# A change to a kernel

A Trainium2 kernel in raw Bass. Each change is traced through the code before it is run; then its result is given, and at the end why.

## The inputs

From the reference program:

~~~python
kernel_name = 'mk_perceiver_d4_seqx_r8_a6d029'
~~~

The reference program's inputs, by name, type and shape:

~~~text
x: float32 [32, 32, 128]
ctx_1024: float32 [32, 257, 128]
fside_Bx16xSxS2_0: float32 [32, 16, 32, 257]
mask_BxS2_bk1: bool [32, 257]
L0_xattn_Wk: float32 [128, 128]
L0_xattn_Wv: float32 [128, 128]
L0_xattn_bv: float32 [128]
L0_xattn_Wq: float32 [128, 128]
L0_xattn_bq: float32 [128]
L0_xattn_Wo: float32 [128, 128]
L0_xattn_bo: float32 [128]
L0_attn_Wq: float32 [128, 128]
L0_attn_Wk: float32 [128, 128]
L0_attn_Wv: float32 [128, 128]
L0_attn_Wg: float32 [128, 128]
L0_attn_Wo: float32 [128, 128]
L0_attn_gamma: float32 [128]
L0_attn_beta: float32 [128]
L0_ffn_Wg: float32 [128, 8]
L0_ffn_Ws1: float32 [128, 256]
L0_ffn_Ws3: float32 [128, 256]
L0_ffn_Ws2: float32 [256, 128]
L0_ffn_We1: float32 [8, 128, 256]
L0_ffn_We3: float32 [8, 128, 256]
L0_ffn_We2: float32 [8, 256, 128]
L1_xattn_Wq: float32 [128, 1024]
L1_xattn_Wkv: float32 [128, 2048]
L1_xattn_Wo: float32 [1024, 128]
L1_xattn_bo: float32 [128]
L1_attn_wq: float32 [128, 128]
L1_attn_wk: float32 [32, 128]
L1_attn_wv: float32 [32, 128]
L1_attn_wo: float32 [128, 128]
L1_ffn_gate_w: float32 [128, 4]
L1_ffn_gate_b: float32 [4]
L1_ffn_dp_w1: float32 [128, 64]
L1_ffn_dp_b1: float32 [64]
L1_ffn_dp_w2: float32 [64, 1]
L1_ffn_dp_b2: float32 [1]
L1_ffn_ew1: float32 [4, 128, 256]
L1_ffn_eb1: float32 [4, 256]
L1_ffn_ew2: float32 [4, 256, 128]
L1_ffn_eb2: float32 [4, 128]
L2_xattn_Wq: float32 [128, 128]
L2_xattn_Wk: float32 [128, 128]
L2_xattn_Wv: float32 [128, 128]
L2_xattn_Wo: float32 [128, 128]
L2_xattn_W1: float32 [512, 128]
L2_xattn_b1: float32 [512]
L2_xattn_W2: float32 [128, 512]
L2_xattn_b2: float32 [128]
L2_xattn_g1: float32 [128]
L2_xattn_be1: float32 [128]
L2_xattn_g2: float32 [128]
L2_xattn_be2: float32 [128]
L2_attn_Wq: float32 [128, 128]
L2_attn_bq: float32 [128]
L2_attn_Wk: float32 [128, 128]
L2_attn_bk: float32 [128]
L2_attn_Wv: float32 [128, 128]
L2_attn_bv: float32 [128]
L2_attn_Wo: float32 [128, 128]
L2_attn_bo: float32 [128]
L2_attn_rel_bias: float32 [32, 16]
L2_attn_W1: float32 [128, 128]
L2_attn_b1: float32 [128]
L2_attn_W2: float32 [128, 128]
L2_attn_b2: float32 [128]
L2_ffn_Wg: float32 [4, 128, 4]
L2_ffn_bg: float32 [4, 4]
L2_ffn_W1: float32 [4, 128, 512]
L2_ffn_b1: float32 [4, 512]
L2_ffn_W2: float32 [4, 512, 128]
L2_ffn_b2: float32 [4, 128]
L3_xattn_Wq: float32 [128, 128]
L3_xattn_bq: float32 [128]
L3_xattn_Wk: float32 [128, 128]
L3_xattn_bk: float32 [128]
L3_xattn_Wv: float32 [128, 128]
L3_xattn_bv: float32 [128]
L3_xattn_Wo: float32 [128, 128]
L3_xattn_bo: float32 [128]
L3_attn_W_qkv: float32 [384, 128]
L3_attn_W_proj: float32 [128, 128]
L3_attn_b_proj: float32 [128]
L3_attn_ln_gamma: float32 [128]
L3_attn_ln_beta: float32 [128]
L3_attn_spatial_centers: float32 [128, 2]
L3_ffn_U1: float32 [128, 32]
L3_ffn_V1: float32 [32, 512]
L3_ffn_b1: float32 [512]
L3_ffn_U2: float32 [512, 32]
L3_ffn_V2: float32 [32, 128]
L3_ffn_b2: float32 [128]
~~~

## The kernel

This version passes the check below. Parts that the changes do not touch are left out, as marked.

~~~python
from contextlib import ExitStack
import concourse.bass as bass
from concourse import mybir
F32 = mybir.dt.float32
I32 = mybir.dt.int32
ALU = mybir.AluOpType
ACT = mybir.ActivationFunctionType
AX = mybir.AxisListType.X
P = 128
B = 32
S = 32
NT = B * S // P
TOK = B * S
KEYS = 257
KPAD = 260
H = 16
HG = 4
DK = 8
FQ = P + 1
DH1 = 64
UNIT = 256
# ... lines 22 to 57 left out
class Tally:
    def __init__(self, eng):
        self.eng, self.n = eng, {}
        self.i, self.per, self.start = None, {}, {}
# ... lines 62 to 64 left out
    def up(self, name, k=1):
        self.n[name] = self.n.get(name, 0) + k
        return self.value(name)
    def loop(self, trips, per, body):
        self.start = dict(self.n)
        with self.eng.Fori(0, trips, 1) as i:
            self.i, self.per = i, per
            body(i)
            self.i, self.per = None, {}
        rise = {k: v - self.start.get(k, 0) for k, v in self.n.items() if v != self.start.get(k, 0)}
        assert rise == per, f"{self.eng.engine}: {rise}"
        for k, v in rise.items():
            self.n[k] = self.start.get(k, 0) + trips * v
# ... lines 78 to 81 left out
def perceiver(nc, ctxT, ctxN, fside, mask, wpack, wrows, l1x_w, units, relb, x_in, out):
    ctx = ExitStack()
    with ctx:
# ... lines 85 to 88 left out
        X = sb("X", [P, NT, P])
        XN = sb("XN", [P, NT, P])
        XNT = sb("XNT", [P, TOK])
        Y = sb("Y", [P, NT, P])
        Z = sb("Z", [P, NT, P])
        ZT = sb("ZT", [P, TOK])
        OT = sb("OT", [P, TOK])
        ACC = sb("ACC", [P, NT, P])
        ACCB = sb("ACCB", [P, NT, P])
        CTX = sb("CTX", [P, 2, 2592])
        WB = sb("WB", [P, 2, WCOLS])
        ST = sb("ST", [P, NT, 6])
        MV = sb("MV", [P, NT, 2])
        SD = sb("SD", [P, 2, NT])
        SM = sb("SM", [P, 1200])
        AR = sb("AR", [P, 18432])
        MK = sb("MK", [P, 3, B], I32)
        PS = ctx.enter_context(nc.psum_tensor("PS", [P, 8, 512], F32))
        PSF = PS[:, :, :].rearrange("p b n -> p (b n)")
        def w(name):
            a, n = SPANS[name]
            return W[:, a:a + n]
        def row(name):
            return RB[:, ROWS.index(name), :]
        def rows_t(name, nt=NT):
            return row(name).unsqueeze(1).broadcast_to([P, nt, P])
# ... lines 115 to 117 left out
        def ar(a, n):
            return AR[:, a:a + n]
        ident = w("ident")
        names = """act_ran dve_ran pool_ran
# ... lines 122 to 126 left out
            l0s_q_ready l0s_staged l0s_scores l0s_max l0s_exp l0s_pt l0s_pt_taken l0s_u l0s_u_taken
            l0a_mm l0a_act l0a_gate l0a_qk l0a_ksum
            gate_mm gate_hidden gate_entropy gate_shift gate_act expert_weights
            up_ready act_half h_ready down_ready down_used
            y_w_ready y_w_taken yq_ready yq_taken ys_ready yclip yexp yu_ready yu_taken yt_ready yt_taken
# ... lines 132 to 138 stand in the diff
        block = ctx.enter_context(nc.Block())
        l0_cT = [CTX[:, q, 0:4 * KPAD].rearrange("p (j k) -> p j k", j=4) for q in range(2)]
        l0_cn = [CTX[:, q, 1040:1040 + 8 * FQ].rearrange("p (j c f) -> p j c f", j=4, c=2) for q in range(2)]
        l0_cl = [CTX[0:1, q, 2072:2072 + 4 * FQ].rearrange("p (j f) -> p j f", j=4) for q in range(2)]
# ... lines 143 to 145 left out
        l0_p = [ar(2304 + KEYS * q, KEYS) for q in range(2)]
# ... lines 147 to 150 left out
        l0_neg = [SM[:, 0 + q:1 + q] for q in range(2)]
        l0_sum = [SM[:, 2 + q:3 + q] for q in range(2)]
        c_buf = lambda k, a, n: CTX[:, k // 2, 1296 * (k % 2) + a:1296 * (k % 2) + a + n]
        c_T = [c_buf(k, 0, KPAD) for k in range(4)]
        c_N = [c_buf(k, KPAD, 2 * FQ).rearrange("p (c f) -> p c f", c=2) for k in range(4)]
        c_F = [c_buf(k, KPAD, HG * KEYS).rearrange("p (g k) -> p g k", g=HG) for k in range(4)]
# ... lines 157 to 166 left out
        y_hi = ar(17924, 3 * B).rearrange("p (c b) -> p c b", c=3)
        y_r = SM[:, 8:12]
        y_at = lambda h: 8 * (h % 2) + h // 2
        x_q = ar(0, TOK)
        x_qb = [ar(1024 + 512 * q, 512) for q in range(2)]
        x_k = [ar(2048 + 257 * q, 257) for q in range(2)]
        x_v = [ar(2564 + 256 * k, 256).rearrange("p (c n) -> p c n", c=2) for k in range(4)]
        x_p = [ar(4100 + 1028 * q, 1028).rearrange("p (g k) -> p g k", g=HG) for q in range(2)]
# ... lines 175 to 188 stand in the diff
        c_q = ar(6144, 1024)
        c_vt = ar(7168, 1024)
        c_p = [ar(8192 + 2048 * half, 2048) for half in range(2)]
        c_pt = [ar(12288 + 2048 * half, 2048) for half in range(2)]
        c_sum = [ar(16384 + 512 * half, 512) for half in range(2)]
        c_red = [SM[:, 64:128], SM[:, 520:584]]
# ... lines 195 to 200 left out
        def to_tokens(u):
            return ZT[:, 64 * u:64 * u + 64], OT[DK * u:DK * u + DK, :].rearrange("i (c x) -> i c x", c=H)
# ... lines 203 to 208 left out
        f_w = SM[:, 128:200].rearrange("p (t e) -> p t e", t=NT)
        g_l = SM[:, 200:264]
        g_e = SM[:, 264:328]
        g_m = SM[:, 328:336]
        g_k = SM[:, 336:344]
        g_rank = SM[:, 344:408]
# ... lines 215 to 223 left out
        def _(sp):
# ... lines 225 to 228 left out
            sp.dma_start(c_last, ctxN[:, 2 * P:KEYS, 0:P].rearrange("b j f -> b (j f)"))\
                .then_inc(sig["last_landed"], 16)
# ... lines 231 to 262 left out
            def l0_load(s, q):
# ... lines 264 to 266 left out
                src = ctxT[bass.ds(s * 4, 4), :, :].rearrange("j p k -> p j k")
                sp.dma_start(l0_cT[q], src).then_inc(sig[f"ctx_landed{q}"], 16)
# ... lines 269 to 271 left out
                for c in range(2):
                    src = ctxN[bass.ds(s * 4, 4), c * P:(c + 1) * P, :].rearrange("j p f -> p j f")
                    sp.dma_start(l0_cn[q][:, :, c, :], src).then_inc(d, 16)
                src = ctxN[bass.ds(s * 4, 4), 2 * P:KEYS, :].rearrange("j p f -> p j f")
                sp.dma_start(l0_cl[q], src).then_inc(d, 16)
# ... lines 277 to 279 left out
            def l1_load(b, k, free):
# ... lines 281 to 283 left out
                sp.dma_start(c_T[k], ctxT[bass.ds(b, 1), :, :].rearrange("j p k -> (j p) k")).then_inc(d, 16)
                src = ctxN[bass.ds(b, 1), 0:2 * P, :].rearrange("j (c p) f -> (j p) c f", c=2)
# ... lines 286 to 297 left out
            def x_load(b, k, free, with_bias):
# ... lines 299 to 303 left out
                if with_bias:
                    src = fside[bass.ds(b, 1), :, :].rearrange("j (g p) k -> (j p) g k", g=HG)
# ... lines 306 to 331 left out
        def _(pe):
# ... lines 333 to 357 left out
                def up(q, hh, first=False):
                    if hh == 0:
                        pe.wait_ge(sig[f"unit_landed{q}"], seen.up(f"unit_landed{q}", 16))
                    for c in range(2):
                        if not first:
                            pe.wait_ge(sig["h_ready"], seen.up("h_ready"))
                        m = pe.matmul(bank(2 * c), WB[:, q, 128 * c:128 * c + 128],
                                      src[:, 512 * hh:512 * hh + 512], start=True, stop=True)
                        if gated:
                            m = pe.matmul(bank(2 * c + 1), WB[:, q, UNIT + 128 * c:UNIT + 128 * c + 128],
                                          src[:, 512 * hh:512 * hh + 512], start=True, stop=True)
                        m.then_inc(sig["up_ready"], 1)
# ... lines 370 to 386 left out
                def body(i):
                    up(1, 1)
                    down(1, 0)
                    up(0, 0)
                    down(1, 1)
                    up(0, 1)
                    down(0, 0)
                    up(1, 0)
                    down(0, 1)
# ... lines 396 to 603 left out
            def self_attention(q, k, v, o):
# ... lines 605 to 612 left out
                project(OT, w(o))
# ... lines 614 to 623 left out
            pe.wait_ge(sig["gate_hidden"], seen.up("gate_hidden"))
            for t in range(NT):
                m = pe.matmul(PS[:, 7, t:t + 1], g_h[0:64, P * t:P * t + P], w("l1f_dp2")[0:64, :],
                              start=True, stop=True)
            m.then_inc(sig["gate_mm"], 1)
# ... lines 629 to 706 stand in the diff
            cross("l2x_k", "l2x_v", True)
            project(OT, w("l2x_o"))
            turn(Z, "stream_ready")
            ff("l2x", ZT)
# ... lines 711 to 721 left out
            project(OT, w("l2a_w2"))
            def moe_round(r):
                turn(XN) if r == 0 else turn(ACC, None)
                src = XNT if r == 0 else ZT
                def gates():
                    for t in range(NT):
                        m = pe.matmul(PS[:, 6, 4 * t:4 * t + 4], src[:, P * t:P * t + P],
                                      w("l2f_gate")[:, 4 * r:4 * r + 4], start=True, stop=True)
                    m.then_inc(sig["gate_mm"], 1)
                ff("l2f", src, gates)
# ... lines 732 to 746 left out
        def _(act):
            seen = Tally(act)
            def f(o, i, fn=ACT.Identity, **k):
                return act.activation(o, i, fn, **k)
            def prepare(fn):
                f(SM[:, 592:593], ident[:, 0:1], fn).then_inc(sig["act_ran"], 1)
# ... lines 753 to 760 left out
            def turned(dst):
                for hh in range(2):
                    act.wait_ge(sig["turned"], seen.up("turned"))
                    act.copy(dst[:, 512 * hh:512 * hh + 512], PS[:, hh, :]).then_inc(sig["turned_taken"], 1)
                    act.wait_ge(sig["turned_taken"], seen.up("turned_taken"))
            def ff(layer, gates=None):
                gated, fn, _ = LAYERS_FF[layer]
                nu = FF_UNITS[layer][1]
                def half(q, hh, landed=False):
# ... lines 770 to 777 left out
                    for c in range(2):
# ... lines 779 to 781 left out
                        f(f_h[hh][:, c, :], PS[:, 2 * c, :], fn,
                                 bias=WB[:, q, 3 * UNIT + c:3 * UNIT + c + 1]).then_inc(sig["h_ready"], 1)
# ... lines 784 to 789 left out
                if trips > 0:
                    def body(i):
                        for q in (1, 0):
                            for hh in range(2):
                                half(q, hh)
                    per = {"up_ready": 8, "act_half": 8, "h_ready": 8} if gated else \
# ... lines 796 to 845 left out
            def weight_products(m_out):
                dst, scale = ((y_A, float(DH1) ** -0.5), (y_M, 1.0))[m_out]
                for k in range(4):
                    act.wait_ge(sig["y_w_ready"], seen.up("y_w_ready"))
                    f(dst[:, 4 * k:4 * k + 4, :], PS[:, 2 + k, :].rearrange("p (h n) -> p h n", h=4),
                      scale=scale).then_inc(sig["y_w_taken"], 1)
# ... lines 852 to 872 left out
            def y_exp(k, first):
# ... lines 874 to 877 left out
                f(y_P[q], y_C[:, 0:2, :], ACT.Exp).then_inc(sig["act_ran"], 1)
                act.wait_ge(sig["act_ran"], seen.up("act_ran"))
                f(y_P_last[q][0:1, :], y_C[0:1, 2, :], ACT.Exp).then_inc(sig["yexp"], 1)
                act.wait_ge(sig["yexp"], seen.up("yexp"))
            def y_t(k, first):
# ... lines 883 to 885 left out
                act.copy(y_V[:, :, k, :], PS[:, 6, :].rearrange("p (h n) -> p h n", h=H)).then_inc(sig["yt_taken"], 1)
# ... lines 887 to 911 left out
            def core(pairs=False):
                for half in range(2):
                    act.wait_ge(sig["c_shift"], seen.up("c_shift"))
                    f(c_p[half], c_p[half], ACT.Exp).then_inc(sig["c_exp"], 1)
# ... lines 916 to 918 left out
                for half in range(2):
                    act.wait_ge(sig["c_pv"], seen.up("c_pv"))
                    f(c_sum[half].rearrange("p (n q) -> p n q", n=16), heads(half)[:, :, 0, :],
                      scale=w("mask4")[:, 0:1]).then_inc(sig["c_first_head"], 1)
                    act.wait_ge(sig["c_first_head"], seen.up("c_first_head"))
                for half in range(2):
# ... lines 925 to 929 left out
                    else:
                        for b in range(4):
                            dst = OT[:, :].rearrange("p (c m b r) -> p b m r c", c=H, m=8, b=4)
                            src = c_sum[half].rearrange("p (b t r c) -> p b t r c", b=4, t=4, r=2)
                            ins = act.copy(dst[:, b, 4 * half:4 * half + 4], src[:, b])
                            name = "c_out" if b == 3 else "act_ran"
                            ins.then_inc(sig[name], 1)
                            act.wait_ge(sig[name], seen.up(name))
            def self_attention(scale, second_norm=False):
                norm_std(None if second_norm else ACT.Exp)
                turned(XNT[:, :])
                act.wait_ge(sig["lin_ready"], seen.up("lin_ready"))
                f(c_q, PSF[:, 1024:2048], scale=scale).then_inc(sig["qkv_taken"], 1)
                act.wait_ge(sig["qkv_taken"], seen.up("qkv_taken"))
                act.copy(c_k, PSF[:, 2048:3072]).then_inc(sig["qkv_taken"], 1)
                act.wait_ge(sig["qkv_taken"], seen.up("qkv_taken"))
                act.copy(c_vt, PSF[:, 3072:4096]).then_inc(sig["qkv_taken"], 1)
                act.wait_ge(sig["qkv_taken"], seen.up("qkv_taken"))
                if second_norm:
                    norm_std(ACT.Exp)
                core()
            self_attention(float(DK) ** -0.5)
            norm_std(ACT.Exp)
            turned(XNT[:, :])
            act.wait_ge(sig["gate_mm"], seen.up("gate_mm"))
            f(g_h[0:64, :], PSF[0:64, 1024:2048], ACT.Relu, bias=col("l1f_dpb1")[0:64, :])\
# ... lines 956 to 958 left out
            f(g_z[:, 2, :], g_z[:, 1, :], ACT.Exp, scale=-1.0).then_inc(sig["gate_act"], 1)
            act.wait_ge(sig["gate_act"], seen.up("gate_act"))
            f(g_z[:, 3, :], g_z[:, 2, :], ACT.Ln, bias=SM[:, 500:501]).then_inc(sig["gate_act"], 1)
            act.wait_ge(sig["gate_act"], seen.up("gate_act"))
            act.wait_ge(sig["gate_shift"], seen.up("gate_shift"))
            f(g_e[:, 0:32], g_e[:, 0:32], ACT.Exp).then_inc(sig["gate_act"], 1)
# ... lines 965 to 1004 stand in the diff
            norm_std(LAYERS_FF["l2x"][1])
            turned(ZT[:, :])
            ff("l2x")
            norm_std()
            norm_std(ACT.Exp)
            turned(XNT[:, :])
            act.wait_ge(sig["lin_ready"], seen.up("lin_ready"))
            for k, c in enumerate("qkv"):
                f(c_tokens.rearrange("p (u k x) -> p k u x", u=H, k=3)[:, k],
                  PSF[:, TOK + TOK * k:2 * TOK + TOK * k].rearrange("p (u x) -> p u x", u=H), bias=col("l2a_b" + c))\
# ... lines 1015 to 1019 left out
            for k, dst in enumerate((c_q, c_k, c_v)):
                ins = act.copy(dst.rearrange("p (m c) -> p m c", c=H),
                               c_pairs.rearrange("p (c k m) -> p k m c", c=H, k=3)[:, k])
                name = "pair_ready" if k == 2 else "qkv_taken"
                ins.then_inc(sig[name], 1)
                act.wait_ge(sig[name], seen.up(name))
            act.wait_ge(sig["pair_turned"], seen.up("pair_turned"))
            act.copy(c_vt, PSF[:, 2048:3072]).then_inc(sig["qkv_taken"], 1)
# ... lines 1028 to 1034 left out
            f(OT[:, :], PSF[:, 1024:2048], bias=col("l2a_b1")).then_inc(sig["lin_taken"], 1)
# ... lines 1036 to 1038 left out
            def gate_exp():
                act.wait_ge(sig["gate_shift"], seen.up("gate_shift"))
                f(g_e[:, 0:32], g_e[:, 0:32], ACT.Exp).then_inc(sig["gate_act"], 1)
# ... lines 1042 to 1054 left out
            act.copy(f_pt, PSF[:, 3072:4096]).then_inc(sig["lin_taken"], 1)
# ... lines 1056 to 1059 left out
        def _(dve):
            seen = Tally(dve)
            def tt(o, a, b, op):
                return dve.tensor_tensor(o, a, b, op)
            def stats(src, tiles):
                for t in tiles:
                    dve.bn_stats(ST[:, t, :], src[:, t, :]).then_inc(sig["dve_ran"], 1)
                    seen.up("dve_ran")
                dve.wait_ge(sig["dve_ran"], seen.up("dve_ran", 0))
            def layernorm(src, dst, eps, signal=True, stats_done=False):
# ... lines 1070 to 1079 left out
                dve.reciprocal(SD[:, 1, :], SD[:, 1, :]).then_inc(sig["dve_ran"], 1)
                dve.wait_ge(sig["dve_ran"], seen.up("dve_ran"))
                for t in range(NT):
                    ins = dve.tensor_scalar(dst[:, t, :], src[:, t, :], MV[:, t, 0:1], SD[:, 1, t:t + 1],
                                            ALU.subtract, ALU.mult)
                    name = "norm_ready" if signal else "dve_ran"
                    ins.then_inc(sig[name], 1)
# ... lines 1087 to 1089 left out
            def affine(dst, g, b):
                tt(dst, dst, rows_t(g), ALU.mult).then_inc(sig["dve_ran"], 1)
                dve.wait_ge(sig["dve_ran"], seen.up("dve_ran"))
                return tt(dst, dst, rows_t(b), ALU.add)
            def residual(dst=X, to=X, last=False):
                for hh in range(2):
                    dve.wait_ge(sig["proj_ready"], seen.up("proj_ready"))
                    ins = tt(flat(dst)[:, 512 * hh:512 * hh + 512], PS[:, 6 + hh, :],
# ... lines 1098 to 1127 left out
                dve.tensor_reduce(g_m, rk, AX, ALU.add).then_inc(sig["dve_ran"], 1)
# ... lines 1129 to 1137 left out
                dve.tensor_reduce(g_m, gl, AX, ALU.max).then_inc(sig["dve_ran"], 1)
# ... lines 1139 to 1141 left out
            def ff(layer, into=ACC, middle=None):
# ... lines 1143 to 1149 left out
                def add(e, hh):
                    dve.wait_ge(sig["down_ready"], seen.up("down_ready"))
                    for t in range(4):
                        y = PS[:, 4 + hh, 128 * t:128 * t + 128]
                        a = into[:, 4 * hh + t, :]
                        if weighed:
                            ins = dve.scalar_tensor_tensor(out=a, in0=y, scalar=f_w[:, 4 * hh + t, bass.ds(e, 1)],
                                                           in1=a, op0=ALU.mult, op1=ALU.add)
                        else:
                            ins = tt(a, y, a, ALU.add)
# ... lines 1160 to 1180 left out
                else:
                    per = {"down_ready": 4, "down_used": 4, "dve_ran": 12}
# ... lines 1183 to 1213 left out
            dve.tensor_copy(c_lastT, PS[:, 7, 0:32]).then_inc(sig["last_taken"], 1)
# ... lines 1215 to 1258 left out
                dve.tensor_scalar(lq[:, t4, :], PS[:, t4, 0:256], 0.0, None, ALU.max).then_inc(sig["dve_ran"], 1)
# ... lines 1260 to 1270 left out
            dve.tensor_reduce(r1, qk.rearrange("p (m d) -> p m d", d=DK), AX, ALU.add).then_inc(sig["dve_ran"], 1)
# ... lines 1272 to 1276 left out
            dve.tensor_reduce(r2, qs.rearrange("p (m d) -> p m d", d=DK), AX, ALU.add).then_inc(sig["dve_ran"], 1)
            dve.wait_ge(sig["dve_ran"], seen.up("dve_ran"))
            dve.tensor_scalar(r2, r2, 1e-6, None, ALU.add).then_inc(sig["dve_ran"], 1)
# ... lines 1280 to 1297 left out
            dve.tensor_copy(g_l, g_e).then_inc(sig["dve_ran"], 1)
            dve.wait_ge(sig["dve_ran"], seen.up("dve_ran"))
            rank_gates(8, w("rank_low8"))
            dve.tensor_scalar(g_rank, g_rank, 2.0, None, ALU.is_lt).then_inc(sig["dve_ran"], 1)
            dve.wait_ge(sig["dve_ran"], seen.up("dve_ran"))
            share(8, g_e)
            dve.tensor_scalar(f_w[:, :, 0:8], f_w[:, :, 0:8], 1.0 / 3.0, None, ALU.mult).then_inc(sig["dve_ran"], 1)
# ... lines 1305 to 1316 left out
            def y_clip(b, first):
# ... lines 1318 to 1320 left out
                for c in range(3):
                    r = slice(0, P) if c < 2 else slice(0, 1)
                    ins = dve.tensor_scalar(y_C[r, c, :], PS[r, 1 + c, :], -5.0, y_hi[r, c, bass.ds(b, 1)],
# ... lines 1324 to 1327 left out
            def y_norm(first):
# ... lines 1329 to 1334 left out
                for a in range(2):
                    ins = tt(y_U[:, 2 * a:2 * a + 2, :], u[:, a, :, 0:P],
# ... lines 1337 to 1360 left out
            def core(kind):
                rows = lambda a: a.rearrange("p (m k) -> p m k", k=32)
                for half, g0, n in [(0, g, 1) for g in range(HG)] + [(1, 0, HG)]:
# ... lines 1364 to 1367 left out
                    src = PSF[:, 2048 * half + 512 * g0:2048 * half + 512 * (g0 + n)]
# ... lines 1369 to 1374 left out
                    dve.tensor_reduce(red, p3, AX, ALU.max).then_inc(sig["dve_ran"], 1)
                    dve.wait_ge(sig["dve_ran"], seen.up("dve_ran"))
                    ins = tt(p3, p3, red.unsqueeze(2).broadcast_to([P, 16 * n, 32]), ALU.subtract)
# ... lines 1378 to 1383 left out
                    dve.tensor_reduce(red, rows(c_p[half]), AX, ALU.add).then_inc(sig["dve_ran"], 1)
# ... lines 1385 to 1409 left out
                for half in range(2):
                    dve.wait_ge(sig["c_first_head"], seen.up("c_first_head"))
                    o = c_sum[half].rearrange("p (n q) -> p n q", n=16)
                    src = PSF[:, 2048 * half:2048 * half + 2048].rearrange("p (n h q) -> p n h q", n=16, h=4)
                    for h in range(1, 4):
                        ins = dve.scalar_tensor_tensor(out=o, in0=src[:, :, h, :], scalar=w("mask4")[:, h:h + 1],
# ... lines 1416 to 1419 left out
            def heads():
                dve.wait_ge(sig["qkv_taken"], seen.up("qkv_taken"))
                seen.up("qkv_taken", 2)
                m4 = w("mask4").unsqueeze(1).unsqueeze(3).broadcast_to([P, 16, 4, 32])
                for half in range(2):
                    q4 = c_q[:, 512 * half:512 * half + 512].rearrange("p (n q) -> p n q", n=16)\
                        .unsqueeze(2).broadcast_to([P, 16, 4, 32])
                    tt(c_qb[:, 2048 * half:2048 * half + 2048].rearrange("p (n h q) -> p n h q", n=16, h=4),
                       q4, m4, ALU.mult).then_inc(sig["c_in"], 1)
# ... lines 1429 to 1442 left out
            dve.tensor_scalar(z(1), z(0), -1.0, None, ALU.mult).then_inc(sig["dve_ran"], 1)
# ... lines 1444 to 1446 left out
            dve.tensor_scalar(z(0), z(0), 0.0, None, ALU.max).then_inc(sig["dve_ran"], 1)
# ... lines 1448 to 1451 left out
            dve.tensor_scalar(z(0), z(0), 0.5, 1.0 / 1.5, ALU.subtract, ALU.mult).then_inc(sig["dve_ran"], 1)
            dve.wait_ge(sig["dve_ran"], seen.up("dve_ran"))
            dve.tensor_scalar(z(0), z(0), 0.0, 1.0, ALU.max, ALU.min).then_inc(sig["dve_ran"], 1)
            dve.wait_ge(sig["dve_ran"], seen.up("dve_ran"))
            dve.tensor_scalar(z(0), z(0), 3.0, 1.0, ALU.mult, ALU.add).then_inc(sig["dve_ran"], 1)
            dve.wait_ge(sig["dve_ran"], seen.up("dve_ran"))
            dve.tensor_scalar(z(1), z(0), 1.5, 1.0, ALU.is_ge, ALU.add).then_inc(sig["dve_ran"], 1)
            dve.wait_ge(sig["dve_ran"], seen.up("dve_ran"))
            dve.tensor_scalar(z(4), z(0), 2.5, None, ALU.is_gt).then_inc(sig["dve_ran"], 1)
# ... lines 1461 to 1463 left out
            dve.tensor_scalar(z(4), z(0), 3.5, None, ALU.is_ge).then_inc(sig["dve_ran"], 1)
# ... lines 1465 to 1474 left out
            tt(rk, rk, z(1).unsqueeze(2).broadcast_to([P, NT, 4]), ALU.is_lt).then_inc(sig["dve_ran"], 1)
# ... lines 1476 to 1479 left out
            def take_queries(bq):
                dve.wait_ge(sig["xq_mm"], seen.up("xq_mm"))
                scale = float(DK) ** -0.5
                if bq:
                    ins = dve.tensor_scalar(x_q, PSF[:, 1024:2048], col(bq), scale, ALU.add, ALU.mult)
                else:
                    ins = dve.tensor_scalar(x_q, PSF[:, 1024:2048], scale, None, ALU.mult)
                ins.then_inc(sig["xq_ready"], 1)
                dve.wait_ge(sig["xq_ready"], seen.up("xq_ready"))
            def cross(biased, bv):
                dve.wait_ge(sig["vlast_ready"], seen.up("vlast_ready"))
                dve.tensor_copy(x_vlast, PS[:, 7, 0:32]).then_inc(sig["vlast_taken"], 1)
                dve.wait_ge(sig["vlast_taken"], seen.up("vlast_taken"))
                def x_max(k, pair):
                    q = k % 2
                    dve.wait_ge(sig["xs_ready"], seen.up("xs_ready"))
                    if biased:
                        if pair == 0:
                            dve.wait_ge(sig[f"ctx_landed{k}"], seen.up(f"ctx_landed{k}", 32))
                        dve.memset(SM[:, 502:503], 0.0)
                        for g in (2 * pair, 2 * pair + 1):
                            ins = dve.tensor_tensor_reduce(
                                out=x_s[q][:, g, :], in0=PS[:, 2 + g, 0:KEYS], in1=c_F[k][:, g, :], scale=-1.0,
                                scalar=3.0e38, op0=ALU.add, op1=ALU.min, accum_out=x_neg[q][:, g:g + 1])
                            name = "xmax" if g % 2 else "dve_ran"
                            ins.then_inc(sig[name], 1)
                            seen.up(name)
                    else:
                        dve.tensor_reduce(x_neg[q][:, 2 * pair:2 * pair + 2],
                                          PS[:, 2 + 2 * pair:4 + 2 * pair, 0:KEYS], AX, ALU.max, negate=True)\
                            .then_inc(sig["xmax"], 1)
                        seen.up("xmax")
                    dve.wait_ge(sig["xmax"], seen.up("xmax", 0))
                def x_turned():
# ... lines 1514 to 1554 stand in the diff
            layernorm(X, XN, LN_EPS, stats_done=True)
            dve.wait_ge(sig["w_l2"], 16)
            take_queries(None)
            for k in range(4):
                seen.up(f"ctx_landed{k}", (16 * (L0X_STEPS // 2) if k < 2 else 0) + 48 * (B // 4))
# ... lines 1560 to 1568 left out
            tt(Z[:, :, :], Z[:, :, :], rows_t("l2x_g2"), ALU.mult).then_inc(sig["dve_ran"], 1)
# ... lines 1570 to 1582 left out
            for m4i in range(4):
                rb = c_rel2[:, :, m4i].unsqueeze(1).broadcast_to([P, 32, 32])
                tt(c_onehot.rearrange("p (k u) -> p k u", k=32), oh, rb, ALU.mult).then_inc(sig["dve_ran"], 1)
                dve.wait_ge(sig["dve_ran"], seen.up("dve_ran"))
                dve.tensor_reduce(c_relb[:, m4i, :], c_onehot.rearrange("p (k u) -> p k u", k=32),
                                      AX, ALU.add).then_inc(sig["dve_ran"], 1)
# ... lines 1589 to 1602 left out
            dve.tensor_copy(flat(ACC), flat(XN)).then_inc(sig["dve_ran"], 1)
# ... lines 1604 to 1612 left out
                dve.tensor_scalar(g_rank[:, 0:32], g_rank[:, 0:32], 2.0, None, ALU.is_lt).then_inc(sig["dve_ran"], 1)
# ... lines 1614 to 1642 left out
        def _(pool):
            seen = Tally(pool)
            for q in range(2):
                pool.memset(y_P_last[q], 0.0).then_inc(sig["pool_ran"], 1)
            pool.memset(ar(17408, 4 * FQ), 0.0).then_inc(sig["pool_ran"], 1)
            pool.wait_ge(sig["pool_ran"], seen.up("pool_ran", 3))
            pool.sem_inc(sig["y_padded"], 1)
            for g in ("l0", "l1", "l2", "l3"):
                a, cols = SPANS["group_" + g]
                if g == "l1":
# ... lines 1653 to 1656 left out
                    pool.dma_start(MK[0:1, 2, :], mask[2 * P:KEYS, :]).then_inc(sig["mask_landed"], 16)
# ... lines 1658 to 1661 left out
            def bias(name):
# ... lines 1663 to 1666 left out
            def stage(s, q):
# ... lines 1668 to 1670 left out
                pool.tensor_copy(l0_qs[q], l0_qp[:, bass.ds(s * P, P)]).then_inc(sig["l0s_staged"], 1)
                pool.wait_ge(sig["l0s_staged"], seen.up("l0s_staged"))
            seen.paired(L0X_STEPS, {"l0s_scores": 2, "l0s_staged": 2}, stage)
            bias("l0x_bo")
# ... lines 1675 to 1679 left out
            bias("l1x_bo")
            seen.up("norm_ready", NT)
            def divide():
                for half in range(2):
                    pool.wait_ge(sig["c_rec"], seen.up("c_rec"))
                    for g in (2, 3):
                        part = c_p[half][:, 512 * g:512 * g + 512].rearrange("p (m k) -> p m k", k=32)
                        rg = c_red[half][:, 16 * g:16 * g + 16].unsqueeze(2).broadcast_to([P, 16, 32])
                        pool.tensor_tensor(part, part, rg, ALU.mult).then_inc(sig["c_divided"], 1)
                        pool.wait_ge(sig["c_divided"], seen.up("c_divided"))
            divide()
            def expert_bias(names):
                pool.wait_ge(sig["expert_weights"], seen.up("expert_weights"))
                for e, name in enumerate(names):
                    we = f_w[:, :, e:e + 1].broadcast_to([P, NT, P])
                    dst = ACCB if e == 0 else Z
                    pool.tensor_tensor(dst[:, :, :], rows_t(name), we, ALU.mult).then_inc(sig["pool_ran"], 1)
                    pool.wait_ge(sig["pool_ran"], seen.up("pool_ran"))
                    if e:
                        ins = pool.tensor_tensor(ACCB[:, :, :], ACCB[:, :, :], Z[:, :, :], ALU.add)
                        name = "bias_ready" if e == 3 else "pool_ran"
                        ins.then_inc(sig[name], 1)
# ... lines 1702 to 1708 stand in the diff
                    if not first:
                        pool.wait_ge(sig["xs_ready"], seen.up("xs_ready", 2))
                    qv = x_q[:, bass.ds(b * 32, 32)].unsqueeze(1).broadcast_to([P, H, 32])
                    pool.tensor_tensor(x_qb[q].rearrange("p (h q) -> p h q", h=H), qv, m16, ALU.mult)\
# ... lines 1713 to 1742 stand in the diff
                pool.dma_start(*to_tokens(u)).then_inc(sig["pair_out_pool"], 16)
            seen.up("norm_ready", 2 * NT)
            pool.wait_ge(sig["norm_ready"], seen.up("norm_ready", NT))
            for r in range(4):
# ... lines 1747 to 1753 stand in the diff
            pool.wait_ge(sig["norm_ready"], seen.up("norm_ready", NT))
            bias("l3f_b2")
    return nc
def kernel(**inputs):
# ... lines 1758 to 1778 left out
    for E in (8, 4):
        e = np.arange(E)
        put(f"rank_low{E}", np.broadcast_to((e[None, :] < e[:, None]).astype(f).reshape(1, -1), (P, E * E)))
# ... lines 1782 to 1825 left out
    src = {"l0x_bo": "L0_xattn_bo", "l0a_gamma": "L0_attn_gamma", "l0a_beta": "L0_attn_beta",
# ... lines 1827 to 1901 left out
~~~

## The check

Each version is built for the chip and then run in the instruction-level simulator with its race detector on. The run must end, and the outputs must be finite and agree with the reference within bounds. A version can fail by a data race, a semaphore race, a deadlock, NaN or inf, wrong values, a read of memory that it has not written, or a refusal by the build. The simulator fills memory that was never written with NaN and refuses most reads of bytes that still belong to an earlier tile. The race detector takes semaphore waits and drains, with what follows from them, as order. Queue order serves between TensorE's matmuls and transposes, except in the row-tile case below; on another engine it does not order a compute instruction's write after an earlier compute instruction's read, whatever the distance. It also counts as data races, when nothing orders them, two engines on one PSUM bank and 32-partition quadrant, reads included; two matmuls from different row tiles of one tiling mode into one bank and quadrant; and two Pool instructions in which different Q7 cores both read or both write the same 16 partitions, the cores being counted from each operand's start partition. A wait on an engine's compute instruction covers its earlier compute instructions. Most reads of SBUF or PSUM bytes last written under another tensor's name are refused, padding included.

## Change 1, to the kernel above

~~~diff
--- before.py
+++ after.py
@@ -132,7 +132,7 @@
             yo_ready yo_taken y_padded
             xq_mm xq_ready xk_ready xk_taken xv_ready xv_taken xqb xs_ready xs_added xmax xexp
             xsum_spread xpt_ready xpt_a xpt_d
-            xu_ready x_out last_landed last_turned last_taken vlast_ready vlast_taken
+            xu_ready xt_ready x_out last_landed last_turned last_taken vlast_ready vlast_taken
             qkv_taken c_in c_scores c_shift c_exp c_rec c_divided c_probs c_pv c_first_head c_heads c_out
             pair_staged pair_landed pair_out_landed pair_out_pool pair_ready pair_turned""".split()
         sig = {n: ctx.enter_context(nc.semaphore(n)) for n in names}
@@ -175,14 +175,14 @@
         x_s = [ar(6156 + 1028 * q, 1028).rearrange("p (g k) -> p g k", g=HG) for q in range(2)]
         x_pt = ar(8212, 1024).rearrange("p (c n) -> p c n", c=2)
         x_m = [ar(9236 + 256 * q, 256).rearrange("p (g a f) -> p g a f", g=HG, a=2) for q in range(2)]
-        x_t = ar(9748, 128)
-        x_u = ar(9876, 64).rearrange("p (a f) -> p a f", a=2)
+        x_t = [ar(9748 + 128 * q, 128).rearrange("p (h n) -> p h n", h=4) for q in range(2)]
+        x_u = ar(10004, 96).rearrange("p (h n) -> p h n", h=3)
         c_last = SM[0:32, 924:1052]
         c_lastT = SM[:, 860:892]
         x_vlast = SM[:, 892:924]
         x_neg = [SM[:, 16 + 4 * q:20 + 4 * q] for q in range(2)]
         x_sum = [SM[:, 24 + 4 * q:28 + 4 * q] for q in range(2)]
-        x_rec = SM[:, 32:64]
+        x_rec = [ar(10100 + 32 * q, 32) for q in range(2)]
         c_qb = ar(0, 4096)
         c_k = ar(4096, 1024)
         c_v = ar(5120, 1024)
@@ -629,78 +629,82 @@
             ff("l1f", XNT)
             def cross(kname, vname, biased):
                 sel = w("head_mask")[:, 0:32]
-                def x_kv(k, first=False):
+                def x_keys(k):
                     pe.wait_ge(sig[f"ctx_landed{k}"], seen.up(f"ctx_landed{k}", 32 if biased else 16))
-                    m = pe.matmul(PS[:, 0, 0:KEYS], w(kname), c_T[k][:, 0:KEYS], start=True, stop=True)
-                    m.then_inc(sig["xk_ready"], 1)
+                    pe.matmul(PS[:, 0, 0:KEYS], w(kname), c_T[k][:, 0:KEYS], start=True, stop=True)\
+                        .then_inc(sig["xk_ready"], 1)
+                def x_values(k, first=False):
                     if not first:
                         pe.wait_ge(sig["xv_taken"], seen.up("xv_taken"))
                     for c in range(2):
                         m = pe.matmul(PS[:, 1, P * c:P * c + P], c_T[k][:, P * c:P * c + P], w(vname),
                                       start=True, stop=True)
                     m.then_inc(sig["xv_ready"], 1)
-                def x_s(q, first):
-                    pe.wait_ge(sig["xk_taken"], seen.up("xk_taken"))
-                    pe.wait_ge(sig["xqb"], seen.up("xqb"))
-                    for pair in range(2):
-                        if not first and biased:
-                            pe.wait_ge(sig["xmax"], seen.up("xmax"))
-                        for g in (2 * pair, 2 * pair + 1):
-                            if not first and not biased:
-                                pe.wait_ge(sig["xexp"], seen.up("xexp"))
-                            m = pe.matmul(PS[:, 2 + g, 0:KEYS], x_qb[q][:, P * g:P * g + P], x_k[q],
-                                          start=True, stop=True)
+                def x_score(q, g, first):
+                    if not first and biased and g % 2 == 0:
+                        pe.wait_ge(sig["xmax"], seen.up("xmax"))
+                    if not first and not biased and g < 3:
+                        pe.wait_ge(sig["xexp"], seen.up("xexp"))
+                    m = pe.matmul(PS[:, 2 + g, 0:KEYS], x_qb[q][:, P * g:P * g + P], x_k[q], start=True, stop=True)
+                    if g % 2:
                         m.then_inc(sig["xs_ready"], 1)
-                def x_turn(q, first, last=False):
-                    if biased or last:
-                        pe.wait_ge(sig["xexp"], seen.up("xexp", HG))
-                    if first:
-                        pe.wait_ge(sig["vlast_taken"], seen.up("vlast_taken"))
-                    else:
-                        pe.wait_ge(sig["x_out"], seen.up("x_out"))
+                def x_turn(q, last=False):
+                    pe.wait_ge(sig["xexp"], seen.up("xexp", HG if biased or last else 1))
                     for c in range(2):
                         for g in range(HG):
                             m = pe.transpose(PS[:, 6 + c, P * g:P * g + P], x_p[q][:, g, P * c:P * c + P], ident)
                         m.then_inc(sig["xpt_ready"], 1)
-                def x_pv(k, last=False):
+                def x_pv(k, first=False, last=False):
                     q = k % 2
                     if last:
                         pe.wait_ge(sig["xv_taken"], seen.up("xv_taken"))
                     pe.wait_ge(sig["xsum_spread"], seen.up("xsum_spread", 2))
                     pe.wait_ge(sig["xpt_a"], seen.up("xpt_a"))
                     pe.wait_ge(sig["xpt_d"], seen.up("xpt_d"))
+                    if not first:
+                        pe.wait_ge(sig["xt_ready"], seen.up("xt_ready", 3))
                     for g in range(HG):
-                        pe.matmul(PS[32 * g:32 * g + 32, 7, 0:64], sel,
+                        pe.matmul(PS[32 * g:32 * g + 32, 1, 384:448], sel,
                                   x_m[q][:, g, :, :].rearrange("p a f -> p (a f)"), start=True, stop=True,
                                   skip_group_check=True)
                     for c in range(2):
                         for g in range(HG):
-                            m = pe.matmul(PS[32 * g:32 * g + 32, 6, 0:128], x_v[k][:, c, 32 * g:32 * g + 32],
+                            m = pe.matmul(PS[32 * g:32 * g + 32, 1, 256:384], x_v[k][:, c, 32 * g:32 * g + 32],
                                           x_pt[:, c, P * g:P * g + P], start=(c == 0), stop=(c == 1),
                                           skip_group_check=True)
                     m.then_inc(sig["xu_ready"], 1)
                 def x_four(first=False, last=False):
                     for k in range(4):
-                        x_s(k % 2, first and k == 0)
-                        if not (first and k == 0):
-                            x_turn((k - 1) % 2, first and k == 1)
-                        end = last and k == 3
+                        q, start, end = k % 2, first and k == 0, last and k == 3
+                        pe.wait_ge(sig["xk_taken"], seen.up("xk_taken"))
+                        pe.wait_ge(sig["xqb"], seen.up("xqb"))
+                        x_score(q, 0, start)
+                        x_score(q, 1, start)
                         if not end:
-                            x_kv((k + 1) % 4)
-                        if not (first and k == 0):
-                            x_pv((k - 1) % 4)
+                            x_keys((k + 1) % 4)
+                        x_score(q, 2, start)
+                        if not start:
+                            x_turn(1 - q)
+                        x_score(q, 3, start)
+                        if not end:
+                            x_values((k + 1) % 4)
+                        if not start:
+                            x_pv((k - 1) % 4, first and k == 1)
                 pe.matmul(PS[:, 7, 0:32], w(vname), c_lastT, start=True, stop=True).then_inc(sig["vlast_ready"], 1)
-                x_kv(0, True)
+                x_keys(0)
+                x_values(0, True)
+                pe.wait_ge(sig["vlast_taken"], seen.up("vlast_taken"))
                 x_four(first=True)
                 seen.loop(B // 4 - 2, {f"ctx_landed{k}": 32 if biased else 16 for k in range(4)} |
                           ({"xmax": 8} if biased else {}) |
-                          {"xexp": 16, "xsum_spread": 8} |
-                          {k: 4 for k in "xk_taken xv_taken xqb xpt_a xpt_d x_out".split()}, lambda i: x_four())
+                          {"xexp": 16, "xsum_spread": 8, "xt_ready": 12} |
+                          {k: 4 for k in "xk_taken xv_taken xqb xpt_a xpt_d".split()}, lambda i: x_four())
                 x_four(last=True)
-                x_turn(1, False, last=True)
+                x_turn(1, last=True)
                 x_pv(3, last=True)
+                seen.up("xt_ready", 3)
                 seen.up("xmax", 2 if biased else 2 * B)
-                pe.wait_ge(sig["x_out"], seen.up("x_out", 1 if biased else 2))
+                pe.wait_ge(sig["x_out"], seen.up("x_out", B if biased else B + 1))
             pe.wait_ge(sig["w_l2"], 16)
             turn(XN)
             wide(2, w("l2x_q"), XNT).then_inc(sig["xq_mm"], 1)
@@ -965,40 +969,40 @@
             act.wait_ge(sig["gate_act"], seen.up("gate_act"))
             ff("l1f")
             def cross(bk):
-                def x_kv(k):
+                def x_keys(k):
                     act.wait_ge(sig["xk_ready"], seen.up("xk_ready"))
                     f(x_k[k % 2], PS[:, 0, 0:KEYS], bias=col(bk) if bk else 0.0).then_inc(sig["xk_taken"], 1)
                     act.wait_ge(sig["xk_taken"], seen.up("xk_taken"))
-                    act.wait_ge(sig["xv_ready"], seen.up("xv_ready"))
-                    act.copy(x_v[k], PS[:, 1, 0:256].rearrange("p (c n) -> p c n", c=2)).then_inc(sig["xv_taken"], 1)
-                    act.wait_ge(sig["xv_taken"], seen.up("xv_taken"))
-                def x_turned():
+                def x_turned(first=False):
                     act.wait_ge(sig["xpt_ready"], seen.up("xpt_ready"))
+                    if not first:
+                        act.wait_ge(sig["xu_ready"], seen.up("xu_ready"))
                     act.copy(x_pt[:, 0, :], PS[:, 6, :]).then_inc(sig["xpt_a"], 1)
                     act.wait_ge(sig["xpt_a"], seen.up("xpt_a"))
                     seen.up("xpt_ready")
-                def x_exp(q):
-                    for g in range(HG):
-                        if g % 2 == 0:
-                            act.wait_ge(sig["xmax"], seen.up("xmax"))
-                        src, scale = (PS[:, 2 + g, 0:KEYS], 1.0) if bk else (x_s[q][:, g, :], -1.0)
-                        ins = f(x_p[q][:, g, :], src, ACT.Exp, bias=x_neg[q][:, g:g + 1], scale=scale,
-                                accum_out=x_sum[q][:, g:g + 1])
-                        ins.then_inc(sig["xexp"], 1)
-                        act.wait_ge(sig["xexp"], seen.up("xexp"))
+                def x_exp(q, g):
+                    if g % 2 == 0:
+                        act.wait_ge(sig["xmax"], seen.up("xmax"))
+                    src, scale = (PS[:, 2 + g, 0:KEYS], 1.0) if bk else (x_s[q][:, g, :], -1.0)
+                    f(x_p[q][:, g, :], src, ACT.Exp, bias=x_neg[q][:, g:g + 1], scale=scale,
+                      accum_out=x_sum[q][:, g:g + 1]).then_inc(sig["xexp"], 1)
+                    act.wait_ge(sig["xexp"], seen.up("xexp"))
                 def x_four(first=False, last=False):
                     for k in range(4):
+                        if not (last and k == 3):
+                            x_keys((k + 1) % 4)
+                        x_exp(k % 2, 0)
                         if not (first and k == 0):
-                            x_turned()
-                        if not (last and k == 3):
-                            x_kv((k + 1) % 4)
-                        x_exp(k % 2)
-                x_kv(0)
+                            x_turned(first and k == 1)
+                        for g in range(1, HG):
+                            x_exp(k % 2, g)
+                x_keys(0)
                 x_four(first=True)
                 seen.loop(B // 4 - 2, {"xexp": 16, "xmax": 8, "xpt_ready": 8} |
-                          {k: 4 for k in "xk_ready xk_taken xv_ready xv_taken xpt_a".split()}, lambda i: x_four())
+                          {k: 4 for k in "xk_ready xk_taken xpt_a xu_ready".split()}, lambda i: x_four())
                 x_four(last=True)
                 x_turned()
+                seen.up("xu_ready")
             norm_std(ACT.Exp)
             turned(XNT[:, :])
             cross(None)
@@ -1514,41 +1518,50 @@
                     dve.wait_ge(sig["xpt_ready"], seen.up("xpt_ready", 2))
                     dve.tensor_copy(x_pt[:, 1, :], PS[:, 7, :]).then_inc(sig["xpt_d"], 1)
                     dve.wait_ge(sig["xpt_d"], seen.up("xpt_d"))
-                def x_tail(b):
+                def x_values(k):
+                    dve.wait_ge(sig["xv_ready"], seen.up("xv_ready"))
+                    dve.tensor_copy(x_v[k], PS[:, 1, 0:256].rearrange("p (c n) -> p c n", c=2))\
+                        .then_inc(sig["xv_taken"], 1)
+                    dve.wait_ge(sig["xv_taken"], seen.up("xv_taken"))
+                def x_tail(b, q, values=None, first=False):
                     dve.wait_ge(sig["xu_ready"], seen.up("xu_ready"))
-                    x4 = x_t.rearrange("p (h q) -> p h q", h=4)
+                    if not first:
+                        dve.wait_ge(sig["x_out"], seen.up("x_out"))
+                    dve.reciprocal(x_rec[q], PS[:, 1, 384:416]).then_inc(sig["xt_ready"], 1)
                     m4 = w("mask4").unsqueeze(2).broadcast_to([P, 4, 32])
-                    tt(x4, PS[:, 6, 0:128].rearrange("p (h q) -> p h q", h=4), m4, ALU.mult)\
-                        .then_inc(sig["dve_ran"], 1)
-                    seen.up("dve_ran")
-                    dve.reciprocal(x_rec, PS[:, 7, 0:32]).then_inc(sig["dve_ran"], 1)
-                    dve.wait_ge(sig["dve_ran"], seen.up("dve_ran"))
-                    dve.tensor_reduce(x_u[:, 0, :], x_t.rearrange("p (h q) -> p q h", h=4), AX, ALU.add)\
-                        .then_inc(sig["dve_ran"], 1)
-                    dve.wait_ge(sig["dve_ran"], seen.up("dve_ran"))
-                    dve.scalar_tensor_tensor(out=x_u[:, 1, :], in0=PS[:, 7, 32:64],
-                                             scalar=x_vlast[:, bass.ds(b, 1)], in1=x_u[:, 0, :],
-                                             op0=ALU.mult, op1=ALU.add).then_inc(sig["dve_ran"], 1)
-                    dve.wait_ge(sig["dve_ran"], seen.up("dve_ran"))
-                    tt(OT[:, bass.ds(b * 32, 32)], x_u[:, 1, :], x_rec, ALU.mult).then_inc(sig["x_out"], 1)
-                    dve.wait_ge(sig["x_out"], seen.up("x_out"))
+                    tt(x_t[q][:, 0:4, :], PS[:, 1, 256:384].rearrange("p (h q) -> p h q", h=4), m4, ALU.mult)\
+                        .then_inc(sig["xt_ready"], 1)
+                    if values is not None:
+                        x_values(values)
+                    dve.wait_ge(sig["xt_ready"], seen.up("xt_ready", 2))
+                    dve.scalar_tensor_tensor(out=x_t[q][:, 0, :], in0=PS[:, 1, 416:448],
+                                             scalar=x_vlast[:, bass.ds(b, 1)], in1=x_t[q][:, 0, :],
+                                             op0=ALU.mult, op1=ALU.add).then_inc(sig["xt_ready"], 1)
+                    dve.wait_ge(sig["xt_ready"], seen.up("xt_ready"))
                 def x_four(c, first=False, last=False):
                     for k in range(4):
+                        nxt = (k + 1) % 4 if not (last and k == 3) else None
                         x_max(k, 0)
                         if not (first and k == 0):
                             x_turned()
                         x_max(k, 1)
                         if not (first and k == 0):
-                            x_tail(c * 4 + (k - 1))
+                            x_tail(c * 4 + (k - 1), (k - 1) % 2, nxt, first and k < 3)
+                        else:
+                            x_values(nxt)
+                x_values(0)
                 x_four(0, first=True)
-                per = {"dve_ran": 24 if biased else 16, "xs_ready": 8, "xmax": 8, "xpt_ready": 8} | \
-                    {k: 4 for k in "xpt_d xu_ready x_out".split()}
+                per = {"dve_ran": 8 if biased else 0, "xs_ready": 8, "xmax": 8, "xpt_ready": 8, "xt_ready": 12} | \
+                    {k: 4 for k in "xpt_d xu_ready x_out xv_ready xv_taken".split()}
                 if biased:
                     per |= {f"ctx_landed{k}": 32 for k in range(4)}
+                else:
+                    per.pop("dve_ran")
                 seen.loop(B // 4 - 2, per, lambda i: x_four(i + 1))
                 x_four(B // 4 - 1, last=True)
                 x_turned()
-                x_tail(B - 1)
+                x_tail(B - 1, 1)
+                dve.wait_ge(sig["x_out"], seen.up("x_out", 2))
                 if bv:
                     dve.tensor_scalar(OT[:, :], OT[:, :], col(bv), None, ALU.add).then_inc(sig["x_out"], 1)
                     dve.wait_ge(sig["x_out"], seen.up("x_out"))
@@ -1702,7 +1715,7 @@
                         pool.wait_ge(sig[name], seen.up(name))
             pool.wait_ge(sig["norm_ready"], seen.up("norm_ready", NT))
             expert_bias([f"l1f_b2_{e}" for e in range(4)])
-            def spread():
+            def spread(extra):
                 pool.wait_ge(sig["xq_ready"], seen.up("xq_ready"))
                 m16 = w("mask16").unsqueeze(2).broadcast_to([P, H, 32])
                 def x_queries(b, q, first):
@@ -1713,30 +1726,55 @@
                         .then_inc(sig["xqb"], 1)
                     pool.wait_ge(sig["xqb"], seen.up("xqb"))
                 fold = w("fold").unsqueeze(1).broadcast_to([P, HG, 32])
-                def x_sums(q):
-                    pool.wait_ge(sig["xexp"], seen.up("xexp", HG))
-                    for a, by in enumerate((x_sum[q], x_p[q][:, :, 256])):
-                        pool.tensor_tensor(x_m[q][:, :, a, :], fold, by.unsqueeze(2).broadcast_to([P, HG, 32]),
-                                           ALU.mult).then_inc(sig["xsum_spread"], 1)
-                        seen.up("xsum_spread")
-                    pool.wait_ge(sig["xsum_spread"], seen.up("xsum_spread", 0))
+                def x_sums(q, a):
+                    if a == 0:
+                        pool.wait_ge(sig["xexp"], seen.up("xexp", HG))
+                    by = x_p[q][:, :, 256] if a else x_sum[q]
+                    pool.tensor_tensor(x_m[q][:, :, a, :], fold, by.unsqueeze(2).broadcast_to([P, HG, 32]),
+                                       ALU.mult).then_inc(sig["xsum_spread"], 1)
+                    seen.up("xsum_spread")
+                def x_tail(b, q, spread=None):
+                    pool.wait_ge(sig["xt_ready"], seen.up("xt_ready", 3))
+                    pool.tensor_tensor(x_u[:, 0:2, :], x_t[q][:, 0:2, :], x_t[q][:, 2:4, :], ALU.add)\
+                        .then_inc(sig["pool_ran"], 1)
+                    seen.up("pool_ran")
+                    if spread is not None:
+                        x_sums(spread, 0)
+                    pool.wait_ge(sig["pool_ran"], seen.up("pool_ran", 0))
+                    pool.tensor_tensor(x_u[:, 2, :], x_u[:, 0, :], x_u[:, 1, :], ALU.add).then_inc(sig["pool_ran"], 1)
+                    seen.up("pool_ran")
+                    if spread is not None:
+                        x_sums(spread, 1)
+                    pool.wait_ge(sig["pool_ran"], seen.up("pool_ran", 0))
+                    pool.tensor_tensor(OT[:, bass.ds(b * 32, 32)], x_u[:, 2, :], x_rec[q], ALU.mult)\
+                        .then_inc(sig["x_out"], 1)
+                    pool.wait_ge(sig["x_out"], seen.up("x_out"))
+                def step(b, q, more=True):
+                    x_tail(b - 1, 1 - q, q)
+                    if more:
+                        x_queries(b + 2, q, False)
                 x_queries(0, 0, True)
                 x_queries(1, 1, True)
-                x_sums(0)
-                def body(i):
-                    for k in range(2):
-                        x_queries(i * 2 + (2 + k), k, False)
-                        x_sums(1 - k)
-                seen.loop(B // 2 - 1, {"xexp": 2 * HG, "xs_ready": 4, "xsum_spread": 4, "xqb": 2}, body)
-                x_sums(1)
+                x_sums(0, 0)
+                x_sums(0, 1)
+                x_queries(2, 0, False)
+                step(1, 1)
+                seen.loop(B // 2 - 2, {"xexp": 2 * HG, "xs_ready": 4, "xsum_spread": 4, "xqb": 2, "xt_ready": 6,
+                                       "pool_ran": 4, "x_out": 2},
+                          lambda i: (step(i * 2 + 2, 0), step(i * 2 + 3, 1)))
+                step(B - 2, 0, False)
+                step(B - 1, 1, False)
+                x_tail(B - 1, 1)
                 seen.up("xs_ready", 4)
+                if extra:
+                    seen.up("x_out")
             pool.wait_ge(sig["norm_ready"], seen.up("norm_ready", NT))
             bias("l2x_be2")
             pool.wait_ge(sig["bias_taken"], 1)
             for j in range(4):
                 pool.dma_start(ACCB[32 * j:32 * j + 32, 0:4, :].rearrange("p t n -> p (t n)"),
                                relb.broadcast_to([32, 512])).then_inc(sig["relb_landed"], 16)
-            spread()
+            spread(False)
             divide()
             pool.wait_ge(sig["c_out"], seen.up("c_out", 4))
             for u in range(11, H):
@@ -1747,7 +1785,7 @@
                 expert_bias([f"l2f_b2_{e}" for e in range(4)])
             pool.wait_ge(sig["norm_ready"], seen.up("norm_ready", NT))
             bias("l3x_bo")
-            spread()
+            spread(True)
             pool.wait_ge(sig["norm_ready"], seen.up("norm_ready", NT))
             bias("l3a_bp")
             divide()
~~~

### Trace

1. The hunks, in order.
- Names: adds semaphore `xt_ready`.
- AR: `x_t[q]` at 9748 and 9876 (128 each), `x_u` 10004..10100, `x_rec[q]` 10100..10164, moved out of SM.
- PE `cross`: `x_kv` splits into `x_keys` (bank 0) and `x_values` (bank 1, columns 0:256). `x_score` runs per g (banks 2 to 5). `x_turn` loses its `x_out` wait. `x_pv` moves from banks 6 and 7 to bank 1, columns 256:448, and waits `xt_ready`.
- ACT `cross`: loses the `x_v` copy; `x_turned` waits `xu_ready`; `x_exp` runs per g.
- DVE `cross`: gains `x_values`; `x_tail` reads bank 1, writes `x_rec[q]` and `x_t[q]`, raises `xt_ready` three times.
- Pool `spread`: gains `x_tail` (writes `x_u` and `OT`, raises `x_out`); `x_sums` splits by `a` and loses its trailing `xsum_spread` wait.

2. Order per step b. V(n), pv(n), tail(n) are batch n's values, product and tail; counts are relative to the start of one `cross`.
PE: scores 0, 1 of b; keys(b+1); score 2; turn(b-1); score 3; V(b+1); pv(b-1).
DVE: `x_max(b,0)`; turned(b-1); `x_max(b,1)`; tail(b-1). Tail(b-1) is: wait `xu_ready` b, reciprocal R, `tt` T, copy of V(b+1), wait on R and T, `scalar_tensor_tensor` S.

3. Counts. PE loop per four steps: `xt_ready` 4×3 = 12; `xexp` unbiased 4×(3+1) = 16, biased 4×4 = 16. Total `xt_ready`: pv(1) to pv(31) give 93, plus `seen.up("xt_ready", 3)` gives 96 = 32 tails × 3. Unbiased `xexp` on PE: 31×4 + 4 = 128. `xv_taken`: V(1) to V(31) plus the last pv make 32. DVE `x_out`: tails 2 to 31 make 30, plus `seen.up("x_out", 2)` gives 32, matching Pool's 32 tails. Pool loop per two steps: `pool_ran` 4, `xt_ready` 6, `xqb` 2, `xsum_spread` 4, `x_out` 2, as declared. Every tally agrees with its constant.

4. Is PE's write of V(b+1) into bank 1 ordered after DVE's earlier reads of bank 1? The Trainium skill, PSUM — Partial Sum Buffer, states that two engines on one bank and quadrant collide even at disjoint columns, so columns 0:256 against 256:448 give no protection. All these accesses span 128 partitions.
- PE's guard in `x_values` is `pe.wait_ge(sig["xv_taken"], seen.up("xv_taken"))`. For V(b+1) the value is b+1, raised by the copy of V(b).
- Step 0: V(1) waits 1, the lone `x_values(0)`. Step 1: V(2) waits 2, the copy in the `else: x_values(nxt)` branch. No tail has run yet, so both close.
- Step 2: V(3) waits `xv_taken` ≥ 3, the copy of V(2), which sits inside tail(0). That wait covers R and T of tail(0), issued earlier on DVE.
- S of tail(0) comes after the copy and reads `in0=PS[:, 1, 416:448]`. `xv_taken` does not cover it, so another wait has to.

5. Which other PE waits stand between S of tail(0) (DVE step 1) and V(3) (PE step 2)? DVE's next instruction after S is `x_max(2,0)`, which raises `xmax` to 5.
- Biased `cross` (the `l2x` call, which runs first): PE step 2 waits `xmax` 3 at score 0 and 4 at score 2. Value 4 is `x_max(1,1)`, issued before tail(0).
- `x_turn` waits `xexp` ≥ 8, the exps of batch 1. These follow `xmax` 4 and, through ACT's `x_turned`, no DVE instruction later than that.
- `xk_taken` ≥ 3 is ACT's keys(2) at the start of its step 1. `xqb` ≥ 3 is `x_queries(2, 0, False)`, issued by Pool before `step(1, 1)` and so before any `xt_ready` wait.
- `ctx_landed` for batch 3 is the first fill of buffer 3 in this `cross`. The waits of `x_load` are left out.
- A wait that covers S is `pe.wait_ge(sig["xt_ready"], seen.up("xt_ready", 3))` in pv(1), which PE issues after V(3).
- So the two matmuls into `PS[:, 1, P * c:P * c + P]` of V(3) are ordered after the copy of V(2) only. On DVE, S follows that same copy at once: both are released by the same event, on bank 1, in all four quadrants. This is a PSUM bank conflict.

6. Does a later trip close it? Step 10: V(11) waits `xv_taken` ≥ 11, the copy in tail(8). `xmax` waits reach 20, that is `x_max(9,1)`, before tail(8). `xqb` ≥ 11 is queries(10), issued in Pool's `step(8)` after Pool's tail(7), which covers `xt_ready` 24, the S of tail(7) and not of tail(8). Step 30: V(31) stands the same way against S of tail(28). The gap recurs in steps 2 to 30. In the unbiased call, score 0 to 2 wait `xexp` 4b-3 to 4b-1 and the turn 4b, all of batch b-1, so the gap is there too.

7. pv(b-1) against DVE in bank 1. pv(b-1) waits `xt_ready` 3(b-1), the S of tail(b-2). The copy of V(b+1) lies in tail(b-1), behind `xu_ready` b. For pv(0), the copy of V(1) is covered by `xpt_d` ≥ 1 and by V(2)'s wait. Both groups use `start=True`: the Trainium skill, PSUM — Partial Sum Buffer, says this clears bits per bank and quadrant but leaves data. The `sel` results stay readable, and each g accumulates c = 0, 1 in its own quadrant. Values hold here.

8. Does Pool's tail(0) block itself? `step(1, 1)` waits `xt_ready` 3, which needs pv(0), which needs `xsum_spread` 2 (issued before) and `xqb` 2. Sums(1) waits `xexp` 8; ACT's step 1 `x_turned(first)` skips `xu_ready`. ACT step 2 waits `xu_ready` 1, from pv(0). PE step 3 needs `xqb` 4 from `step(1, 1)`, and pv(1) needs sums(1), available by then. The chain advances; no deadlock shows.

9. Turn banks. turn(b-1) writes banks 6 and 7 after pv(b-2), which waited `xpt_a` and `xpt_d` for the previous copies. The first turn follows the new `vlast_taken` wait. `x_pt` rewrite: ACT waits `xu_ready`; DVE's turned(b-1) follows its tail(b-2), which waited the same.

10. New SBUF buffers. DVE tail(b) waits `x_out` b-1, Pool's tail(b-2), the last reader of `x_t[q]` and `x_rec[q]`. Each is written before Pool reads it, under `AR`. Pool rewrites `x_u[:, 0:2]` after waiting on its own `x_out`. Pool operands are SBUF only; DVE ops take one PSUM input. One further suspicion: PE waits `xsum_spread` in twos, and Pool no longer waits on it itself. Sums(b+1) follow `xt_ready` of tail(b), hence pv(b), so those increments come after PE's wait.

11. Weighing. Counts, operands and liveness check out. The fault found is V(b+1) on TensorE against S of tail(b-2) on VectorE in bank 1, unordered on every schedule, first at step 2 of the `l2x` cross-attention. The race detector should report it as a data race before any output is compared.

Verdict before the run: it fails with a data race (chance of passing: 5 in 100).

### Result

The version failed with a data race.

~~~text
PsumBankConflict: PSUM bank conflict (core 0): DVE READ(PS) and the earlier PE WRITE(PS) both use PSUM bank 1, partitions 0-31, and nothing orders them: the earlier instruction is PE instruction #1814 and engine DVE is only synchronized with PE instructions through #1799.
Prior Instruction I-2201 :  PE Matmult out=[dt.float32@PS_set+640:[[4096, 128], [1, 128]]] in=[dt.float32@W_set+2737:[[6081, 128], [1, 128]], dt.float32@CTX_set+4016:[[5184, 128], [1, 128]]] start_tensor_calc=True stop_tensor_calc=True tile_size=(128, 128) tile_position=(0, 0)  update:S[xv_ready]++1
Current Instruction I-7732 : DVE TensorScalarPtr wait:S[xt_ready]>=2 out=[dt.float32@AR_set+9748:[[18432, 128], [1, 32]]] in=[dt.float32@PS_set+928:[[4096, 128], [1, 32]], dt.float32@SM_set+892:[[1200, 128], [1, 1]], dt.float32@AR_set+9748:[[18432, 128], [1, 32]]] op0=AluOpType.mult reverse0=False op1=AluOpType.add reverse1=False apply_transpose=False is_tensor_scalar_addr=False is_scalar_tensor_tensor=True is_tensor_tensor_scan=False negate_second_output=False  update:S[xt_ready]++1
~~~

## Trying a fix

Steps 4 to 6 found this fault. The write, PE #1814 at `PS_set+640` from `CTX_set+4016`, is V(3) with c = 1; the DVE read at `PS_set+928`, waiting `xt_ready` >= 2, is S of tail(0). A repair must put S under `xv_taken`; issuing it before the copy does so in both calls.

~~~diff
--- before.py
+++ after.py
@@ -1532,10 +1532,10 @@
                     tt(x_t[q][:, 0:4, :], PS[:, 1, 256:384].rearrange("p (h q) -> p h q", h=4), m4, ALU.mult)\
                         .then_inc(sig["xt_ready"], 1)
-                    if values is not None:
-                        x_values(values)
                     dve.wait_ge(sig["xt_ready"], seen.up("xt_ready", 2))
                     dve.scalar_tensor_tensor(out=x_t[q][:, 0, :], in0=PS[:, 1, 416:448],
                                              scalar=x_vlast[:, bass.ds(b, 1)], in1=x_t[q][:, 0, :],
                                              op0=ALU.mult, op1=ALU.add).then_inc(sig["xt_ready"], 1)
+                    if values is not None:
+                        x_values(values)
                     dve.wait_ge(sig["xt_ready"], seen.up("xt_ready"))
                 def x_four(c, first=False, last=False):
~~~

V(b+1) waits for the copy of V(b), which now follows S of tail(b-2), so every DVE read of bank 1 precedes the write. The new risk is that `xt_ready` no longer covers the copy. pv(b-1) still waits `xpt_d` b, raised after all of tail(b-2), and the last pv waits `xv_taken`. No count changes. What remains is a fault hidden behind the first, or one in the left-out waits of `x_load`. Chance of passing: 87 in 100.

The patched version passed the check.

The run confirms that, with S ahead of the copy, the check finds no conflict in either call of `cross`; the patched version was not run on a chip. The patch cures the fault: `xv_taken` now covers S. The "must" of the try was too strong: moving the `xt_ready` wait of pv(b-1) ahead of V(b+1) on TensorE would order the same pair; that form was not run. It gives up the copy as work between T and the wait before S, and keeps the rest of the change. No other printed place needs mending.

## Why change 1 failed

The rule is in the message and in the Trainium skill, PSUM — Partial Sum Buffer: two engines on one bank and quadrant collide even at disjoint columns. In the kernel before the change the same `xv_taken` wait sufficed, because the only printed reader of bank 1 in `cross` was ACT's copy, which raised it.

By that page an overlap on a chip raises `PSUM_COLLISION` and mostly corrupts the read (not run).

The trace in hindsight. Steps 4 and 5 decided it: they named V(3) against the `scalar_tensor_tensor` of tail(0) in bank 1, the pair reported. Step 5 left the waits of `x_load` open, those lines being left out; the message settles that they do not order this pair. The recurrence at later steps and in the unbiased call (step 6) was not shown by a run of its own, since the failing run stopped at the first conflict. The `xsum_spread` doubt of step 10 concerns lines that the patch does not touch, and the checker raised nothing on the patched version. The trace named no second fault, and none showed.

To carry over. When a change packs a second TensorE output into a PSUM bank at other columns, list every access by another engine to that bank in the 32-partition quadrants written, and check that waits, with what follows from them, order each matmul after the earlier accesses and before the later ones. A wait on a semaphore raised midway through the reader's sequence does not by itself cover the reads after it.
